# A change to a kernel

A Trainium2 kernel in raw Bass. Each change is traced through the code before it is run; then its result is given, and at the end why.

## The inputs

The reference program's inputs, by name, type and shape:

~~~text
x: float32 [8, 64, 256, 256]
L0_conv_mlp1_w: float32 [192, 64]
L0_conv_mlp1_b: float32 [192]
L0_conv_mlp2_w: float32 [64, 64]
L0_conv_mlp2_b: float32 [64]
L0_conv_sa1_w: float32 [64, 64]
L0_conv_sa2_w: float32 [128, 64]
L0_conv_bn_gamma: float32 [64]
L0_conv_bn_beta: float32 [64]
L1_conv_w1_real: float32 [64, 64, 32, 32]
L1_conv_w1_imag: float32 [64, 64, 32, 32]
L1_conv_w2_real: float32 [64, 64, 32, 32]
L1_conv_w2_imag: float32 [64, 64, 32, 32]
~~~

## The kernel

This version passes the check below. Parts that the changes do not touch are left out, as marked.

~~~python
from contextlib import ExitStack
import concourse.bass as bass
from concourse import mybir
import numpy as np
F32 = mybir.dt.float32
ACT = mybir.ActivationFunctionType
ALU = mybir.AluOpType
AX_X = mybir.AxisListType.X
P = 128
B, C, H, W = 8, 64, 256, 256
M1, M2 = 32, 32
NPIX = H * W
EPS = 1e-5
HALF = H // 2
NS = 4
DIRS = ((0, 1, 2, 3), (2, 3, 0, 1))
TR = 16
NT = H // TR
NQ = B // 2
SP_ = 8
SC = SP_ * W
LAYOUT = ((0, 0, 2), (1, 0, 1), (0, 1, 0), (1, 1, 3))
PITCH = W + 2
# ... lines 24 to 26 left out
KX = 2 * M1
CG = 8
NG = C // CG
# ... lines 30 to 50 left out
    spread = np.stack([1.0 * (p[:, None] == d * C + c[None, :]) for d in range(2)], 1)
# ... lines 52 to 80 left out
def program(nc, x, w1m, b1m, w2m, b2m, sa1, sa2, gamma, beta, wr1, wi1, wr2, wi2, const, out):
    top = ExitStack()
    with top:
        def sem(name):
            return top.enter_context(nc.semaphore(name))
        x1 = nc.dram_tensor("x1_scratch", (NQ, H, 2, C, W), F32, kind="Internal").ap()
        xd = nc.dram_tensor("modes_in", (P, B, 2, KX, M2), F32, kind="Internal").ap()
        yd = nc.dram_tensor("modes_out", (2 * B, KX, M2, C), F32, kind="Internal").ap()
        xd_part = xd.rearrange("(c a) b r k m -> a c b r k m", a=2)
        x_bc = x.rearrange("b c h w -> (b c) (h w)")
        x_rows = x.rearrange("b c h w -> (b c) h w")
        x1_rows = x1.rearrange("q h e c w -> h q e (c w)")
        out_rows = out.rearrange("b c h w -> h (b c) w")
        psum = top.enter_context(nc.psum_tensor("psum", [P, 4096], F32))
        def bank(n, cols=512, parts=P, first=0):
            return psum[first:first + parts, n * 512:n * 512 + cols]
        def sb(ctx, name, shape):
            return ctx.enter_context(nc.sbuf_tensor(name, shape, F32))
        def table(ctx, names):
            t = sb(ctx, "tab_" + "_".join(names), [P, sum(OFF[n][1] for n in names)])
            at, got = 0, {}
            for n in names:
                o, k = OFF[n]
                got[n] = (t[:, at:at + k], const[:, o:o + k])
# ... lines 105 to 117 stand in the diff
            ecol = sb(ph, "ecol", [P, NQ * NT * 2])
            erow = sb(ph, "erow", [P, NQ * 2])
            junk = sb(ph, "junk", [P, W])
            names = ["ident", "group", "chan", "halfones", "ones", "dmask", "spread", "npix"]
            T = table(ph, names)
            ident, group, chan, halfones, ones, dmask, spread, npix = (T[n][0] for n in names)
            w1d = sb(ph, "w1d", [P, 2, C])
            w2d = sb(ph, "w2d", [C, 2, C])
            sa1s = sb(ph, "sa1s", [C, C])
            sa2s = sb(ph, "sa2s", [P, C])
# ... lines 128 to 130 left out
            w1t = sb(ph, "w1t", [C, P])
            w2t = sb(ph, "w2t", [P, 2, C])
            sa1t = sb(ph, "sa1t", [C, C])
            sa2t = sb(ph, "sa2t", [C, P])
            sm = sb(ph, "sm", [P, 32, B])
# ... lines 136 to 140 left out
            soft = sb(ph, "soft", [B, 6, C])
            bart = sb(ph, "bart", [P, B])
# ... lines 143 to 153 stand in the diff
                    with sp.Fori(0, NQ) as q:
                        for t in range(NT):
                            sp.wait_ge(stat_dve, q * NT + t + 1)
                            sp.wait_ge(stat_act, q * NT + t + 1)
                            sp.dma_start(XT[t % NX][:, :],
                                         x_bc[bass.ds(q * P, P), t * TR * W:(t + 1) * TR * W]
                                         ).then_inc(s_x[t % NX], 16)
                @block.gpsimd
                def _(pool):
                    for n in names:
                        pool.dma_start(T[n][0], T[n][1]).then_inc(weights, 16)
                    for j in range(2):
                        pool.dma_start(w1d[:, j, :], w1m[0:P, :]).then_inc(weights, 16)
                        pool.dma_start(w2d[:, j, :], w2m).then_inc(weights, 16)
                        for n, v in enumerate((b2m, gamma, beta)):
                            pool.dma_start(vec[j * C:(j + 1) * C, n:n + 1],
                                           v.rearrange("(p a) -> p a", a=1)).then_inc(weights, 16)
                    pool.dma_start(sa1s[:, :], sa1).then_inc(weights, 16)
                    pool.dma_start(sa2s[:, :], sa2).then_inc(weights, 16)
# ... lines 173 to 178 stand in the diff
                    act.sem_inc(edge_order, 1)
                    with act.Fori(0, NQ) as b:
                        k = 0
                        for t in range(NT):
                            act.wait_ge(s_x[t % NX], b * (NT // NX * 16) + (t // NX + 1) * 16)
                            xt = XT[t % NX][:, :].rearrange("p (r w) -> p r w", w=W)
                            todo = [(xt[:, :, 0], ecol, b * (NT * 2) + t * 2, TR),
                                    (xt[:, :, W - 1], ecol, b * (NT * 2) + t * 2 + 1, TR)]
                            if t == 0:
                                todo.append((xt[:, 0, :], erow, b * 2, W))
                            if t == NT - 1:
                                todo.append((xt[:, TR - 1, :], erow, b * 2 + 1, W))
                            for src, dst, idx, width in todo:
                                act.wait_ge(edge_order, b * (NT * 2 + 2) + k + 1)
                                act.activation(junk[:, 0:width], src, ACT.Copy,
                                               accum_out=dst[:, bass.ds(idx, 1)]).then_inc(edge_order, 1)
# ... lines 195 to 200 stand in the diff
                    for b in range(NQ):
                        for t in range(NT):
                            dve.wait_ge(s_x[t % NX], b * (NT // NX * 16) + (t // NX + 1) * 16)
                            for q in range(8):
                                at = (b * NT + t) * 48 + q * 6
                                last = nc.vector.bn_stats(stats[:, at:at + 6], XT[t % NX][:, q * 512:(q + 1) * 512])
                            last.then_inc(stat_dve, 1)
                        dve.wait_ge(stat_dve, NX + (b + 1) * NT)
                        nc.vector.bn_aggr(raw[:, b, 0:2], stats[:, b * NT * 48:(b + 1) * NT * 48])
                    dve.wait_ge(edge_order, NQ * (NT * 2 + 2) + 1)
# ... lines 211 to 217 stand in the diff
                     "kscale", "A", "mr", "mrb", "Bneg", "Bias", "npsum", "td", "pooled", "pool_copy", "pool_t",
                     "at", "squeeze", "gelu", "excite", "h0", "hmax", "l0", "exps", "esum", "rsum", "bar",
                     "bar_t", "bart", "shift_in", "z", "zb", "mask", "w2s", "shift_out", "cb", "cbr", "rhs",
                     "mats", "wall")
            def at_(name):
                return STEPS.index(name)
            prep = sem("prep")
# ... lines 225 to 238 stand in the diff
                    last.then_inc(prep, 1)
                    pe.wait_ge(prep, at_("group_mean"))
# ... lines 241 to 251 left out
                    for q in range(4):
# ... lines 253 to 258 left out
                        last = nc.tensor.matmul(o, npix[0:1, :], b1r[:, k], start=False, stop=True)
# ... lines 260 to 272 left out
                                     start=True, stop=True).then_inc(prep, 1)
                    pe.wait_ge(prep, at_("shift_out"))
# ... lines 275 to 305 stand in the diff
                                             bank(6 + d, NQ * 6).rearrange("p (b k) -> p k b", k=6))
                    last.then_inc(prep, 1)
                    dve.wait_ge(prep, at_("dev"))
# ... lines 309 to 375 left out
                    v.tensor_tensor(diag[:, :, :], ident[0:C, 0:C].unsqueeze(1).to_broadcast([C, B, C]),
                                    sm[0:C, 6, :].unsqueeze(2).to_broadcast([C, B, C]), ALU.mult).then_inc(prep, 1)
                    dve.wait_ge(prep, at_("td"))
                    for d, (edge, sg) in enumerate(((23, 1.0), (23, -1.0), (22, 1.0), (22, -1.0))):
# ... lines 380 to 385 stand in the diff
                    v.tensor_copy(at[:, :], bank(1, B, C)).then_inc(prep, 1)
                    dve.wait_ge(prep, at_("h0"))
# ... lines 388 to 397 left out
                    dve.wait_ge(prep, at_("bar"))
                    v.tensor_tensor(soft[:, 1, :], soft[:, 3, :], soft[:, 5, :], ALU.mult)
# ... lines 400 to 405 stand in the diff
                    v.tensor_tensor(sm[:, 14, :], sm[:, 13, :], bart[:, :], ALU.mult).then_inc(prep, 1)
                    dve.wait_ge(prep, at_("mask"))
                    v.tensor_tensor(mb[:, :, :], bart[:, :].unsqueeze(2).to_broadcast([P, B, NS]),
                                    dmask.unsqueeze(1).to_broadcast([P, B, NS]), ALU.mult).then_inc(prep, 1)
                    dve.wait_ge(prep, at_("w2s"))
                    v.tensor_tensor(w2s[:, :, :], bank(2).rearrange('p (b c) -> p b c', b=B),
                                    w2t[:, 0, :].unsqueeze(1).to_broadcast([P, B, C]), ALU.mult).then_inc(prep, 1)
                    dve.wait_ge(prep, at_("cb"))
                    v.tensor_scalar(sm[:, 15, :], bank(3, B), vec[:, 0:1], None, ALU.add).then_inc(prep, 1)
# ... lines 415 to 584 stand in the diff
                        dve.wait_ge(sig_done, n + 1)
                        nc.vector.scalar_tensor_tensor(out=G[n % 4][:, :], in0=psum[:, k * SC:(k + 1) * SC],
                                                       scalar=pcur[j][:, 3:4], in1=G[n % 4][:, :],
# ... lines 588 to 598 left out
        KEPT = 1
        x1_kept = [sb(top, f"x1_tile{i}", [P, 2, CG, W]) for i in range(KEPT)]
        ph = ExitStack()
        with ph:
            T = table(ph, ["frow", "fcol", "both", "ident"])
            frow = T["frow"][0].rearrange("p (a m) -> p a m", a=2)
            fcol = T["fcol"][0].rearrange("p (a k m) -> p a k m", a=2, k=2)
            both, ident = T["both"][0], T["ident"][0]
            NX = 4
# ... lines 608 to 611 left out
            part = [sb(ph, f"fwd_part{i}", [P, C // 2]) for i in range(2)]
# ... lines 613 to 624 left out
            RC = 4
# ... lines 626 to 629 left out
            def loaded_by(t):
                return (t // NX + 1) * 32
            with nc.Block() as block:
                @block.sync
                def _(sp):
                    for n in ("frow", "fcol", "both", "ident"):
                        sp.dma_start(*T[n]).then_inc(tab, 16)
                    for t in range(B * NG):
                        c, g = t // NG, t % NG * CG
                        if t >= NX:
                            sp.wait_ge(row_done, 2 * (t - NX + 1))
                            sp.wait_ge(sq_done, 4 * (t - NX + 1))
                        for a in (1, 0):
                            sp.dma_start(XW[t % NX][:, a, :, :].rearrange("p c w -> p (c w)"),
                                         x1_rows[a * P:(a + 1) * P, c // 2, c % 2, g * W:(g + CG) * W]
                                         ).then_inc(loaded[t % NX], 16)
# ... lines 646 to 755 left out
                    def store(c):
                        act.wait_ge(neg_done, c + 1)
                        for half, r, q, w in ((0, 0, 0, 2), (1, 0, 2, 1), (1, 1, 0, 1)):
                            act.dma_start(xd_part[half, :, c, r:r + w, :, :].rearrange("p r k m -> p (r k m)"),
                                          XB[:, q:q + w, :, :].rearrange("p r k m -> p (r k m)")).then_inc(modes_stored, 16)
# ... lines 761 to 856 left out
        ph = ExitStack()
        with ph:
            MC = 2 * P
            XF = 2 * CG * W
            wide = sb(ph, "weights_or_rows", [P, 2 * C * MC])
            mid = sb(ph, "modes_or_terms", [P, 2 * 2 * B * MC])
            low = sb(ph, "mixed_or_halves", [P, 2 * M2 * C])
            WT = [wide[:, i * C * MC:(i + 1) * C * MC].rearrange("p (o m) -> p o m", o=C) for i in range(2)]
# ... lines 865 to 870 stand in the diff
            xm = xd.rearrange("p b r k m -> p (b r) (k m)")
            NCH = KX * M2 // MC // 2
            T = table(ph, ["irow", "icol"])
            irow, icol = T["irow"][0], T["icol"][0]
            NX = NG
            XW = x1_kept + [wide[:, i * XF:(i + 1) * XF].rearrange("p (a c w) -> p a c w", a=2, c=CG)
                            for i in range(NX - KEPT)]
            IN_W0 = KEPT + C * MC // XF
            YA = [low[:, i * M2 * C:(i + 1) * M2 * C].rearrange("p (k c) -> p k c", c=C) for i in range(2)]
            YY = [mid[:, i * 2 * M2 * C:(i + 1) * 2 * M2 * C].rearrange("p (o r k) -> p o r k", r=2, k=M2)
                  for i in range(2)]
            TS = [sb(ph, f"inv_t{i}", [P, W]) for i in range(2)]
            tab, y_loaded = sem("inv_tables"), [sem(f"inv_y_loaded{i}") for i in range(2)]
            loaded = [sem(f"inv_loaded{i}") for i in range(NX)]
            stored = [sem(f"inv_stored{i}") for i in range(NX)]
            y_mean, same_done, cross_done, row_done, row_out, col_done, added = (
                sem("inv_" + n) for n in ("y_mean", "same", "cross", "row", "row_out", "col", "added"))
            NR = C // 2
# ... lines 889 to 892 left out
            def group_at(n):
                return (n + NG - KEPT) % NG * CG
            with nc.Block() as block:
# ... lines 896 to 909 stand in the diff
                    def x_load(t):
                        c, c0 = B - 1 - t // NG, group_at(t % NG)
                        for a in (1, 0):
                            sp.dma_start(XW[t % NX][:, a, :, :].rearrange("p c w -> p (c w)"),
                                         x1_rows[a * P:(a + 1) * P, c // 2, c % 2, c0 * W:(c0 + CG) * W]
                                         ).then_inc(loaded[t % NX], 16)
                    def y_load(i):
# ... lines 917 to 936 stand in the diff
                    pe.sem_inc(mixed, 4)
                    pe.wait_ge(zero, 1)
# ... lines 939 to 945 stand in the diff
                                    for ky in range(M2):
                                        for k in range(4):
# ... lines 948 to 950 left out
                                            last = nc.tensor.matmul(psum[32 * k:32 * k + 2 * B, at:at + C],
# ... lines 952 to 965 left out
                    def cols(n):
# ... lines 967 to 969 left out
                        for a in range(2):
                            last = nc.tensor.matmul(bank(n % 2 * 2 + a), TS[n % 2][:, a * P:(a + 1) * P], icol,
# ... lines 972 to 978 left out
                @block.scalar
                def _(act):
# ... lines 981 to 1000 stand in the diff
                                act.wait_ge(out_act, i * 4 + j * 2 + h + 2 * NCH * s + 3)
                                act.wait_ge(out_dve, i * 4 + j * 2 + h + 2 * NCH * s + 3)
# ... lines 1003 to 1010 left out
                    def same(i, k):
                        act.wait_ge(y_mean, i + 1)
                        if i >= 2:
                            act.wait_ge(row_done, (i - 1) * NR)
# ... lines 1015 to 1020 stand in the diff
                        i = n // NR
# ... lines 1022 to 1028 left out
                def _(dve):
# ... lines 1030 to 1056 left out
                    for n in range(B * NR):
                        i, t, cp = n // NR, n // 4, n % 4
                        xw = XW[t % NX][:, :, 2 * cp:2 * cp + 2, :].rearrange("p a c w -> p a (c w)")
                        if cp == 0 and t >= KEPT:
                            dve.wait_ge(loaded[t % NX], (t // NX + (t % NX >= KEPT)) * 32)
                        dve.wait_ge(col_done, n + 1)
# ... lines 1063 to 1074 stand in the diff
                        for a in range(2):
                            pool.dma_start(out_rows[a * P:(a + 1) * P, c * C + c0:c * C + c0 + CG, :],
                                           XW[t % NX][:, a, :, :]).then_inc(stored[t % NX], 16)
                    for q in range(NX):
                        pool.wait_ge(stored[q], B * NG // NX * 32)
# ... lines 1080 to 1098 left out
~~~

## The check

Each version is built for the chip and then run in the instruction-level simulator with its race detector on. The run must end, and the outputs must be finite and agree with the reference within bounds. A version can fail by a data race, a semaphore race, a deadlock, NaN or inf, wrong values, a read of memory that it has not written, or a refusal by the build. The simulator fills memory that was never written with NaN and refuses most reads of bytes that still belong to an earlier tile. The race detector takes semaphore waits and drains, with what follows from them, as order. Queue order serves between TensorE's matmuls and transposes, except in the row-tile case below; on another engine it does not order a compute instruction's write after an earlier compute instruction's read, whatever the distance. It also counts as data races, when nothing orders them, two engines on one PSUM bank and 32-partition quadrant, reads included; two matmuls from different row tiles of one tiling mode into one bank and quadrant; and two Pool instructions in which different Q7 cores both read or both write the same 16 partitions, the cores being counted from each operand's start partition. A wait on an engine's compute instruction covers its earlier compute instructions. Most reads of SBUF or PSUM bytes last written under another tensor's name are refused, padding included.

## Change 1, to the kernel above

~~~diff
--- before.py
+++ after.py
@@ -105,13 +105,24 @@
                 at += k
             return got
         params = sb(top, "params", [P, B, 4])
-        wall = sb(top, "wall", [P, B, P])
         sums = sb(top, "sums", [P, B * NT])
         mrow = sb(top, "mrow", [1, B * C])
         ph = ExitStack()
         with ph:
             NX = 4
-            XT = [sb(ph, f"stat_x{i}", [P, TR * W]) for i in range(NX)]
+            wall = sb(ph, "wall", [P, B, P])
+            tiles = sb(ph, "tiles", [P, NX * TR * W])
+            XT = [tiles[:, i * TR * W:(i + 1) * TR * W] for i in range(NX)]
+            NU, NV = 6, 4
+            OWN = SP_ + 2
+            TAPS = SP_ + 1
+            U = [sb(ph, f"mix_u{i}", [P, OWN * PITCH]) for i in range(NU)]
+            V = [sb(ph, f"mix_v{i}", [P, TAPS * PITCH]) for i in range(NV)]
+            XC = [tiles[:, i * SC:(i + 1) * SC] for i in range(4)]
+            G = [tiles[:, (4 + i) * SC:(5 + i) * SC] for i in range(4)]
+            one = sb(ph, "one", [P, OWN, 2])
+            wcur = [sb(ph, f"wcur{i}", [P, 2, P]) for i in range(2)]
+            pcur = [sb(ph, f"pcur{i}", [P, 6]) for i in range(2)]
             stats = sb(ph, "stats", [P, NQ * NT * 8 * 6])
             raw = sb(ph, "raw", [P, NQ, 6])
             st = sb(ph, "st", [P, 6, B])
@@ -143,11 +154,11 @@
             diag = sb(ph, "diag", [C, B, C])
             w2s = sb(ph, "w2s", [P, B, C])
             mb = sb(ph, "mb", [P, B, NS])
-            rhs = sb(ph, "rhs", [P, B, NS, C])
+            rhs = stats[:, 0:B * NS * C].rearrange("p (b d o) -> p b d o", b=B, d=NS)
             s_x = [sem(f"stat_loaded{i}") for i in range(NX)]
             stat_dve, stat_act = sem("stat_dve_done"), sem("stat_act_done")
             edge_order = sem("edge_order")
-            weights = sem("weights_loaded")
+            weights, turned = sem("weights_loaded"), sem("weights_turned")
             with nc.Block() as block:
                 @block.sync
                 def _(sp):
@@ -173,6 +184,13 @@
                     pool.dma_start(b1c[:, :], b1m[0:P].rearrange("(p a) -> p a", a=1)).then_inc(weights, 16)
                     pool.dma_start(b1r[:, :], b1m[0:P].rearrange("(a p) -> a p", a=1)).then_inc(weights, 16)
                     pool.wait_ge(weights, 16 * (len(names) + 14))
+                @block.tensor
+                def _(pe):
+                    pe.wait_ge(weights, 16 * (len(names) + 14))
+                    nc.tensor.transpose(bank(0, P, C), w1d[:, 0, :], ident)
+                    nc.tensor.transpose(bank(1, C), w2d[:, :, :].rearrange("p a c -> p (a c)"), ident[0:C, 0:C])
+                    nc.tensor.transpose(bank(2, C, C), sa1s[:, :], ident[0:C, 0:C])
+                    nc.tensor.transpose(bank(3, P, C), sa2s[:, :], ident).then_inc(turned, 1)
                 @block.scalar
                 def _(act):
                     act.sem_inc(stat_act, NX)
@@ -195,6 +213,12 @@
                                 k += 1
                             act.wait_ge(edge_order, b * (NT * 2 + 2) + k + 1)
                             act.sem_inc(stat_act, 1)
+                    act.wait_ge(turned, 1)
+                    act.activation(w1t[:, :], bank(0, P, C), ACT.Copy)
+                    act.activation(w2t[:, 0, :], bank(1, C), ACT.Copy)
+                    act.activation(w2t[:, 1, :], bank(1, C), ACT.Copy)
+                    act.activation(sa1t[:, :], bank(2, C, C), ACT.Copy)
+                    act.activation(sa2t[:, :], bank(3, P, C), ACT.Copy)
                 @block.vector
                 def _(dve):
                     dve.sem_inc(stat_dve, NX)
@@ -211,7 +235,7 @@
                     nc.vector.reduce_sum(raw[:, :, 2:4],
                                          ecol[:, :].rearrange("p (b t e) -> p b e t", t=NT, e=2), axis=AX_X)
                     nc.vector.tensor_copy(raw[:, :, 4:6], erow[:, :].rearrange("p (b e) -> p b e", e=2))
-            STEPS = ("transposes", "evac_w", "spread", "st", "group_mean", "dev", "dev2", "devar", "group_var", "veps",
+            STEPS = ("spread", "st", "group_mean", "dev", "dev2", "devar", "group_var", "veps",
                      "std", "rstd", "nmean", "cdiff", "rdiff", "cdiffr",
                      "rdiffr", "chan_sums", "cs_copy", "bmean", "bmean8", "var_r", "dev_c", "var_rr", "dev_c2",
                      "bvar", "bsum", "absg1", "absg2", "bn_sums", "bveps", "bstd", "brstd", "wbn", "gwbn",
@@ -225,14 +249,66 @@
             r, nmean, mr = sm[:, 6, :], sm[:, 8, :], sm[:, 11, :]
             k1 = col[:, 12:13]
             mean, var = st[:, 0, :], st[:, 1, :]
+            loaded = [sem(f"mix_loaded{i}") for i in range(NU)]
+            stored = [sem(f"mix_stored{i}") for i in range(4)]
+            one_set, batch_ready = sem("mix_one_set"), sem("mix_batch_ready")
+            padded, low_done, up_done, doubled = (sem("mix_" + n) for n in ("padded", "v_low", "v_up", "doubled"))
+            xc_done, sig_done, conv_done = (sem("mix_" + n) for n in ("xc", "sig", "conv"))
+            h_done, o_done = sem("mix_h"), sem("mix_o")
+            NB = H // SP_
+            NI = NQ * NB
+            SHIFT = PITCH + 1
+            x1_out = x1.rearrange("q h e c w -> q (e c) h w")
+            def rows_of(t):
+                return t[:, :].rearrange("p (r w) -> p r w", w=PITCH)
+            def loads_of(n):
+                return 2 if n % NB in (0, NB - 1) else 1
+            def loaded_by(n):
+                return 16 * sum(loads_of(m) for m in range(n % NU, n + 1, NU))
+            later, wall_set, mean_set = sem("mix_later"), sem("mix_wall_set"), sem("mix_mean_set")
             with nc.Block() as block:
+                @block.sync
+                def _(sp):
+                    for n in range(NI):
+                        q, t = n // NB, n % NB
+                        pair, u = slice(q * P, (q + 1) * P), rows_of(U[n % NU])
+                        if n >= NU:
+                            sp.wait_ge(conv_done, n - NU + 1)
+                        r0 = t * SP_ - 1
+                        lo, hi = max(r0, 0), min(r0 + OWN, H)
+                        sp.dma_start(u[:, lo - r0:hi - r0, 1:W + 1],
+                                     x_rows[pair, lo:hi, :]).then_inc(loaded[n % NU], 16)
+                        if t == 0:
+                            sp.dma_start(u[:, 0:1, 1:W + 1], x_rows[pair, 0:1, :]).then_inc(loaded[n % NU], 16)
+                        if t == NB - 1:
+                            sp.dma_start(u[:, OWN - 1:OWN, 1:W + 1], x_rows[pair, H - 1:H, :]
+                                         ).then_inc(loaded[n % NU], 16)
+                    for k in range(4):
+                        sp.wait_ge(stored[k], NI // 4 * 16)
+                @block.gpsimd
+                def _(pool):
+                    nc.gpsimd.memset(one[:, :, :], 1.0).then_inc(one_set, 1)
+                    pool.wait_ge(one_set, 1)
+                    def pad(n):
+                        pool.wait_ge(loaded[n % NU], loaded_by(n))
+                        if n >= 2:
+                            pool.wait_ge(up_done, n - 1)
+                        u = rows_of(U[n % NU])
+                        nc.gpsimd.tensor_tensor(u[:, :, 0:W + 2:W + 1], u[:, :, 1:W + 1:W - 1], one[:, :, :],
+                                                ALU.mult).then_inc(padded, 1)
+                    def up(n):
+                        pool.wait_ge(padded, min(n + 2, NI))
+                        if n >= NV:
+                            pool.wait_ge(conv_done, n - NV + 1)
+                        k = TAPS * PITCH - 1
+                        nc.gpsimd.tensor_copy(V[n % NV][C:P, 0:k], U[n % NU][C:P, SHIFT:SHIFT + k]).then_inc(up_done, 1)
+                    pad(0)
+                    for n in range(NI):
+                        if n + 1 < NI:
+                            pad(n + 1)
+                        up(n)
                 @block.tensor
                 def _(pe):
-                    nc.tensor.transpose(bank(0, P, C), w1d[:, 0, :], ident)
-                    nc.tensor.transpose(bank(1, C), w2d[:, :, :].rearrange("p a c -> p (a c)"), ident[0:C, 0:C])
-                    nc.tensor.transpose(bank(2, C, C), sa1s[:, :], ident[0:C, 0:C])
-                    nc.tensor.transpose(bank(3, P, C), sa2s[:, :], ident).then_inc(prep, 1)
-                    pe.wait_ge(prep, at_("spread"))
                     for d in range(2):
                         last = nc.tensor.matmul(bank(6 + d, NQ * 6), spread[:, d * P:(d + 1) * P],
                                                 raw[:, :, :].rearrange("p b k -> p (b k)"), start=True, stop=True)
@@ -275,31 +351,111 @@
                     nc.tensor.matmul(bank(3, B), w2t[:, :, :].rearrange("p a c -> p (a c)"), sm[:, 14, :],
                                      start=True, stop=True).then_inc(prep, 1)
                     pe.wait_ge(prep, at_("mats"))
-                    for b in range(B):
-                        last = nc.tensor.matmul(psum[:, b * 256:(b + 1) * 256],
+                    def mats_of(b):
+                        return nc.tensor.matmul(psum[:, 2048 + b * 256:2048 + (b + 1) * 256],
                                                 w1d[:, :, :].rearrange("p a c -> p (a c)"),
                                                 rhs[:, b, :, :].rearrange("p d o -> p (d o)"),
                                                 start=True, stop=True)
-                    last.then_inc(prep, 1)
+                    mats_of(0)
+                    mats_of(1).then_inc(prep, 1)
+                    pe.wait_ge(later, 1)
+                    for b in range(2, B):
+                        last = mats_of(b)
+                    last.then_inc(later, 1)
+                    for n in range(NI):
+                        j, k = n // NB % 2, n % 2
+                        if n % NB == 0:
+                            pe.wait_ge(batch_ready, n // NB + 1)
+                        pe.wait_ge(doubled, n + 1)
+                        if n == 1:
+                            pe.wait_ge(later, 3)
+                        if n >= 2:
+                            pe.wait_ge(h_done, n - 1)
+                        taps = (rows_of(U[n % NU]), rows_of(V[n % NV]))
+                        for m in range(2):
+                            for q in range(4):
+                                for e in range(2):
+                                    r0 = 1 - m + q * 2
+                                    last = nc.tensor.matmul(bank(k * 4 + q, 512, C, e * C),
+                                                            wcur[j][:, e, m * C:(m + 1) * C],
+                                                            taps[e][:, r0:r0 + 2, m:m + W],
+                                                            start=(m == 0), stop=(m == 1))
+                        last.then_inc(conv_done, 1)
                 @block.scalar
                 def _(act):
+                    def low(n):
+                        act.wait_ge(padded, n + 1)
+                        if n >= NV:
+                            act.wait_ge(conv_done, n - NV + 1)
+                        k = TAPS * PITCH
+                        nc.scalar.activation(V[n % NV][0:C, 0:k], U[n % NU][C:P, 0:k], ACT.Copy).then_inc(low_done, 1)
+                    def centre(n):
+                        j = n // NB % 2
+                        if n == 0:
+                            act.wait_ge(mean_set, 1)
+                        elif n % NB == 0:
+                            act.wait_ge(batch_ready, n // NB + 1)
+                        act.wait_ge(loaded[n % NU], loaded_by(n))
+                        if n >= 4:
+                            act.wait_ge(o_done, n - 3)
+                        nc.scalar.activation(XC[n % 4][:, :].rearrange("p (r w) -> p r w", w=W),
+                                             rows_of(U[n % NU])[:, 1:SP_ + 1, 1:W + 1],
+                                             ACT.Identity, bias=pcur[j][:, 4:5]).then_inc(xc_done, 1)
+                    def gate(n):
+                        j = n // NB % 2
+                        if n % NB == 0:
+                            act.wait_ge(batch_ready, n // NB + 1)
+                        act.wait_ge(xc_done, n + 1)
+                        if n >= 4:
+                            act.wait_ge(stored[n % 4], n // 4 * 16)
+                        nc.scalar.activation(G[n % 4][:, :], XC[n % 4][:, :], ACT.Sigmoid,
+                                             bias=pcur[j][:, 1:2], scale=pcur[j][:, 0:1]).then_inc(sig_done, 1)
+                    def store(n):
+                        q, y0 = n // NB, n % NB * SP_
+                        act.wait_ge(o_done, n + 1)
+                        act.dma_start(x1_out[q:q + 1, :, y0:y0 + SP_, :].rearrange("b p r w -> (b p) r w"),
+                                      G[n % 4][:, :].rearrange("p (r w) -> p r w", w=W)).then_inc(stored[n % 4], 16)
                     act.wait_ge(prep, at_("std"))
                     act.activation(sm[:, 5, :], sm[:, 4, :], ACT.Sqrt).then_inc(prep, 1)
                     act.wait_ge(prep, at_("bstd"))
                     act.activation(col[:, 3:4], col[:, 2:3], ACT.Sqrt).then_inc(prep, 1)
+                    low(0)
                     act.wait_ge(prep, at_("gelu"))
                     act.activation(gt[:, :], bank(2, B, C), ACT.Gelu).then_inc(prep, 1)
                     act.wait_ge(prep, at_("exps"))
                     act.activation(soft[:, 3:5, :], soft[:, 1:3, :], ACT.Exp).then_inc(prep, 1)
+                    centre(0)
+                    for n in range(1, 3):
+                        low(n)
+                        centre(n)
+                    gate(0)
+                    for n in range(NI):
+                        if n >= 1:
+                            store(n - 1)
+                        if n + 1 < NI:
+                            gate(n + 1)
+                        if n + 3 < NI:
+                            centre(n + 3)
+                            low(n + 3)
+                    store(NI - 1)
                 @block.vector
                 def _(dve):
                     v = nc.vector
-                    dve.wait_ge(prep, at_("evac_w"))
-                    v.tensor_copy(w1t[:, :], bank(0, P, C))
-                    v.tensor_copy(w2t[:, 0, :], bank(1, C))
-                    v.tensor_copy(w2t[:, 1, :], bank(1, C))
-                    v.tensor_copy(sa1t[:, :], bank(2, C, C))
-                    v.tensor_copy(sa2t[:, :], bank(3, P, C)).then_inc(prep, 1)
+                    def take(q, j):
+                        nc.vector.tensor_copy(wcur[j][:, :, :], wall[:, 2 * q:2 * q + 2, :])
+                        for e in range(2):
+                            h = slice(e * C, (e + 1) * C)
+                            b = q * 2 + e
+                            if q > 0:
+                                nc.vector.tensor_scalar(pcur[j][h, 4:5], params[h, b, 2:3], -1.0, None, ALU.mult)
+                            last = nc.vector.tensor_copy(pcur[j][h, 0:4], params[h, b, :])
+                        last.then_inc(batch_ready, 1)
+                    def double(n):
+                        dve.wait_ge(xc_done, n + 1)
+                        dve.wait_ge(low_done, n + 1)
+                        dve.wait_ge(up_done, n + 1)
+                        k = TAPS * PITCH - 1
+                        nc.vector.tensor_copy(U[n % NU][C:P, 0:k], U[n % NU][0:C, SHIFT:SHIFT + k]).then_inc(doubled, 1)
                     dve.wait_ge(prep, at_("st"))
                     for d in range(2):
                         last = v.tensor_copy(st[:, :, d::2],
@@ -380,6 +536,10 @@
                         last = v.scalar_tensor_tensor(out=td[:, d, :], in0=sm[:, edge, :], scalar=sg,
                                                       in1=sm[:, 31, :], op0=ALU.mult, op1=ALU.add)
                     last.then_inc(prep, 1)
+                    for e in range(2):
+                        h = slice(e * C, (e + 1) * C)
+                        last = v.tensor_scalar(pcur[0][h, 4:5], params[h, e, 2:3], -1.0, None, ALU.mult)
+                    last.then_inc(mean_set, 1)
                     dve.wait_ge(prep, at_("pool_copy"))
                     v.tensor_copy(asb[:, :], psum[0:B, 0:C]).then_inc(prep, 1)
                     dve.wait_ge(prep, at_("at"))
@@ -400,6 +560,7 @@
                     v.tensor_tensor(soft[:, 2, :], soft[:, 4, :], soft[:, 5, :], ALU.mult).then_inc(prep, 1)
                     dve.wait_ge(prep, at_("bart"))
                     v.tensor_copy(bart[:, :], bank(0, B)).then_inc(prep, 1)
+                    double(0)
                     dve.wait_ge(prep, at_("z"))
                     v.tensor_scalar(sm[:, 13, :], bank(1, B), b1c[:, :], None, ALU.add).then_inc(prep, 1)
                     dve.wait_ge(prep, at_("zb"))
@@ -415,170 +576,30 @@
                     dve.wait_ge(prep, at_("cbr"))
                     v.tensor_tensor(params[:, 0:B, 3], sm[:, 15, :], r, ALU.mult).then_inc(prep, 1)
                     dve.wait_ge(prep, at_("rhs"))
-                    for b in range(B):
-                        last = v.tensor_tensor(rhs[:, b, :, :], w2s[:, b, :].unsqueeze(1).to_broadcast([P, NS, C]),
+                    def rhs_of(b):
+                        return v.tensor_tensor(rhs[:, b, :, :], w2s[:, b, :].unsqueeze(1).to_broadcast([P, NS, C]),
                                                mb[:, b, :].unsqueeze(2).to_broadcast([P, NS, C]), ALU.mult)
-                    last.then_inc(prep, 1)
-                    dve.wait_ge(prep, at_("wall"))
-                    mats = psum[:, 0:B * 256].rearrange("p (b d o) -> p b d o", b=B, d=NS)
-                    for b in range(B):
+                    rhs_of(0)
+                    rhs_of(1).then_inc(prep, 1)
+                    for b in range(2, B):
+                        last = rhs_of(b)
+                    last.then_inc(later, 1)
+                    mats = psum[:, 2048:2048 + B * 256].rearrange("p (b d o) -> p b d o", b=B, d=NS)
+                    def wall_of(b0, b1):
                         for half, slot, d in LAYOUT:
                             h = slice(half * C, (half + 1) * C)
-                            v.tensor_scalar(wall[h, b, slot * C:(slot + 1) * C], mats[h, b, d, :],
-                                            sm[h, 6, b:b + 1], None, ALU.mult)
-        ph = ExitStack()
-        with ph:
-            NU, NV = 6, 4
-            OWN = SP_ + 2
-            TAPS = SP_ + 1
-            U = [sb(ph, f"mix_u{i}", [P, OWN * PITCH]) for i in range(NU)]
-            V = [sb(ph, f"mix_v{i}", [P, TAPS * PITCH]) for i in range(NV)]
-            XC = [sb(ph, f"centred{i}", [P, SC]) for i in range(4)]
-            G = [sb(ph, f"gated{i}", [P, SC]) for i in range(4)]
-            one = sb(ph, "one", [P, OWN, 2])
-            wcur = [sb(ph, f"wcur{i}", [P, 2, P]) for i in range(2)]
-            pcur = [sb(ph, f"pcur{i}", [P, 6]) for i in range(2)]
-            loaded = [sem(f"mix_loaded{i}") for i in range(NU)]
-            stored = [sem(f"mix_stored{i}") for i in range(4)]
-            one_set, batch_ready = sem("mix_one_set"), sem("mix_batch_ready")
-            padded, low_done, up_done, doubled = (sem("mix_" + n) for n in ("padded", "v_low", "v_up", "doubled"))
-            xc_done, sig_done, conv_done = (sem("mix_" + n) for n in ("xc", "sig", "conv"))
-            h_done, o_done = sem("mix_h"), sem("mix_o")
-            NB = H // SP_
-            NI = NQ * NB
-            SHIFT = PITCH + 1
-            x1_out = x1.rearrange("q h e c w -> q (e c) h w")
-            def rows_of(t):
-                return t[:, :].rearrange("p (r w) -> p r w", w=PITCH)
-            def loads_of(n):
-                return 2 if n % NB in (0, NB - 1) else 1
-            def loaded_by(n):
-                return 16 * sum(loads_of(m) for m in range(n % NU, n + 1, NU))
-            with nc.Block() as block:
-                @block.sync
-                def _(sp):
-                    for n in range(NI):
-                        q, t = n // NB, n % NB
-                        pair, u = slice(q * P, (q + 1) * P), rows_of(U[n % NU])
-                        if n >= NU:
-                            sp.wait_ge(conv_done, n - NU + 1)
-                        r0 = t * SP_ - 1
-                        lo, hi = max(r0, 0), min(r0 + OWN, H)
-                        sp.dma_start(u[:, lo - r0:hi - r0, 1:W + 1],
-                                     x_rows[pair, lo:hi, :]).then_inc(loaded[n % NU], 16)
-                        if t == 0:
-                            sp.dma_start(u[:, 0:1, 1:W + 1], x_rows[pair, 0:1, :]).then_inc(loaded[n % NU], 16)
-                        if t == NB - 1:
-                            sp.dma_start(u[:, OWN - 1:OWN, 1:W + 1], x_rows[pair, H - 1:H, :]
-                                         ).then_inc(loaded[n % NU], 16)
-                    for k in range(4):
-                        sp.wait_ge(stored[k], NI // 4 * 16)
-                @block.gpsimd
-                def _(pool):
-                    nc.gpsimd.memset(one[:, :, :], 1.0).then_inc(one_set, 1)
-                    pool.wait_ge(one_set, 1)
-                    def pad(n):
-                        pool.wait_ge(loaded[n % NU], loaded_by(n))
-                        if n >= 2:
-                            pool.wait_ge(up_done, n - 1)
-                        u = rows_of(U[n % NU])
-                        nc.gpsimd.tensor_tensor(u[:, :, 0:W + 2:W + 1], u[:, :, 1:W + 1:W - 1], one[:, :, :],
-                                                ALU.mult).then_inc(padded, 1)
-                    def up(n):
-                        pool.wait_ge(padded, min(n + 2, NI))
-                        if n >= NV:
-                            pool.wait_ge(conv_done, n - NV + 1)
-                        k = TAPS * PITCH - 1
-                        nc.gpsimd.tensor_copy(V[n % NV][C:P, 0:k], U[n % NU][C:P, SHIFT:SHIFT + k]).then_inc(up_done, 1)
-                    pad(0)
-                    for n in range(NI):
-                        if n + 1 < NI:
-                            pad(n + 1)
-                        up(n)
-                @block.tensor
-                def _(pe):
-                    for n in range(NI):
-                        j, k = n // NB % 2, n % 2
-                        if n % NB == 0:
-                            pe.wait_ge(batch_ready, n // NB + 1)
-                        pe.wait_ge(doubled, n + 1)
-                        if n >= 2:
-                            pe.wait_ge(h_done, n - 1)
-                        taps = (rows_of(U[n % NU]), rows_of(V[n % NV]))
-                        for m in range(2):
-                            for q in range(4):
-                                for e in range(2):
-                                    r0 = 1 - m + q * 2
-                                    last = nc.tensor.matmul(bank(k * 4 + q, 512, C, e * C),
-                                                            wcur[j][:, e, m * C:(m + 1) * C],
-                                                            taps[e][:, r0:r0 + 2, m:m + W],
-                                                            start=(m == 0), stop=(m == 1))
-                        last.then_inc(conv_done, 1)
-                @block.scalar
-                def _(act):
-                    def low(n):
-                        act.wait_ge(padded, n + 1)
-                        if n >= NV:
-                            act.wait_ge(conv_done, n - NV + 1)
-                        k = TAPS * PITCH
-                        nc.scalar.activation(V[n % NV][0:C, 0:k], U[n % NU][C:P, 0:k], ACT.Copy).then_inc(low_done, 1)
-                    def centre(n):
-                        j = n // NB % 2
-                        if n % NB == 0:
-                            act.wait_ge(batch_ready, n // NB + 1)
-                        act.wait_ge(loaded[n % NU], loaded_by(n))
-                        if n >= 4:
-                            act.wait_ge(o_done, n - 3)
-                        nc.scalar.activation(XC[n % 4][:, :].rearrange("p (r w) -> p r w", w=W),
-                                             rows_of(U[n % NU])[:, 1:SP_ + 1, 1:W + 1],
-                                             ACT.Identity, bias=pcur[j][:, 4:5]).then_inc(xc_done, 1)
-                    def gate(n):
-                        j = n // NB % 2
-                        if n % NB == 0:
-                            act.wait_ge(batch_ready, n // NB + 1)
-                        act.wait_ge(xc_done, n + 1)
-                        if n >= 4:
-                            act.wait_ge(stored[n % 4], n // 4 * 16)
-                        nc.scalar.activation(G[n % 4][:, :], XC[n % 4][:, :], ACT.Sigmoid,
-                                             bias=pcur[j][:, 1:2], scale=pcur[j][:, 0:1]).then_inc(sig_done, 1)
-                    def store(n):
-                        q, y0 = n // NB, n % NB * SP_
-                        act.wait_ge(o_done, n + 1)
-                        act.dma_start(x1_out[q:q + 1, :, y0:y0 + SP_, :].rearrange("b p r w -> (b p) r w"),
-                                      G[n % 4][:, :].rearrange("p (r w) -> p r w", w=W)).then_inc(stored[n % 4], 16)
-                    for n in range(3):
-                        centre(n)
-                        low(n)
-                    gate(0)
-                    for n in range(NI):
-                        if n >= 1:
-                            store(n - 1)
-                        if n + 1 < NI:
-                            gate(n + 1)
-                        if n + 3 < NI:
-                            centre(n + 3)
-                            low(n + 3)
-                    store(NI - 1)
-                @block.vector
-                def _(dve):
-                    def take(q, j):
-                        for e in range(2):
-                            h = slice(e * C, (e + 1) * C)
-                            b = q * 2 + e
-                            nc.vector.tensor_copy(wcur[j][:, e, :], wall[:, b, :])
-                            nc.vector.tensor_copy(pcur[j][h, 0:4], params[h, b, :])
-                            last = nc.vector.tensor_scalar(pcur[j][h, 4:5], params[h, b, 2:3], -1.0, None, ALU.mult)
-                        last.then_inc(batch_ready, 1)
-                    def double(n):
-                        dve.wait_ge(xc_done, n + 1)
-                        dve.wait_ge(low_done, n + 1)
-                        dve.wait_ge(up_done, n + 1)
-                        k = TAPS * PITCH - 1
-                        nc.vector.tensor_copy(U[n % NU][C:P, 0:k], U[n % NU][0:C, SHIFT:SHIFT + k]).then_inc(doubled, 1)
+                            last = v.tensor_tensor(wall[h, b0:b1, slot * C:(slot + 1) * C], mats[h, b0:b1, d, :],
+                                                   sm[h, 6, b0:b1].unsqueeze(2).to_broadcast([C, b1 - b0, C]), ALU.mult)
+                        return last
+                    dve.wait_ge(prep, at_("wall"))
+                    wall_of(0, 2).then_inc(wall_set, 1)
+                    dve.wait_ge(wall_set, 1)
                     take(0, 0)
+                    dve.wait_ge(later, 2)
+                    wall_of(2, B).then_inc(later, 1)
                     dve.wait_ge(batch_ready, 1)
-                    for n in range(2):
-                        double(n)
+                    dve.wait_ge(later, 3)
+                    double(1)
                     for n in range(NI):
                         q, j, k = n // NB, n // NB % 2, n % 2
                         dve.wait_ge(conv_done, n + 1)
@@ -865,6 +886,7 @@
             XM = [mid[:, i * 2 * B * MC:(i + 1) * 2 * B * MC].rearrange("p (b m) -> p b m", m=MC) for i in range(2)]
             YS = [low[:, i * M2 * C:(i + 1) * M2 * C] for i in range(2)]
             w_loaded = [sem(f"mode_loaded{i}") for i in range(2)]
+            p_loaded = [sem(f"mode_weights{i}") for i in range(2)]
             y_stored = [sem(f"mode_stored{i}") for i in range(2)]
             mixed, out_act, out_dve, zero = sem("mode_mixed"), sem("mode_out_act"), sem("mode_out_dve"), sem("mode_zero")
             views = [[a.rearrange("i o x y -> i o (x y)") for a in pair] for pair in ((wr1, wi1), (wr2, wi2))]
@@ -896,14 +918,11 @@
                 @block.sync
                 def _(sp):
                     for s in range(2):
-                        with sp.Fori(0, NCH // 2) as i:
-                            for j in range(2):
-                                sp.wait_ge(mixed, (i * 2 + j) * 2 + 2 * NCH * s + 2)
-                                cw = i * 2 + j
-                                sp.dma_start(WT[j][0:P:2, :, :],
-                                             views[s][0][:, :, bass.ds(cw * MC, MC)]).then_inc(w_loaded[j], 16)
-                                pos = cw * MC if s == 0 else cw * (-MC) + (KX * M2 - MC)
-                                sp.dma_start(XM[j][:, :, :], xm[:, :, bass.ds(pos, MC)]).then_inc(w_loaded[j], 16)
+                        for cw in range(NCH):
+                            j = cw % 2
+                            sp.wait_ge(mixed, 2 * (s * NCH + cw) + 2)
+                            pos = cw * MC if s == 0 else KX * M2 - MC - cw * MC
+                            sp.dma_start(XM[j][:, :, :], xm[:, :, pos:pos + MC]).then_inc(w_loaded[j], 16)
                         if s == 0:
                             for n in ("irow", "icol"):
                                 sp.dma_start(*T[n]).then_inc(tab, 16)
@@ -917,20 +936,21 @@
                         if i >= 2:
                             sp.wait_ge(same_done, PIECES * (i - 1))
                             sp.wait_ge(cross_done, 4 * (i - 1))
+                        if i == 1:
+                            for j in range(2):
+                                sp.wait_ge(y_stored[j], 2 * NCH * 64 + 16)
                         c = B - 1 - i
                         sp.dma_start(YA[i % 2][:, :, :], yd[2 * c:2 * c + 2, :, :, :].rearrange("q k m c -> (q k) m c")
                                      ).then_inc(y_loaded[i % 2], 16)
                     sp.wait_ge(mixed, 2 * 2 * NCH + 2)
                     for t in range(KEPT, IN_W0):
                         x_load(t)
-                    for j in range(2):
-                        sp.wait_ge(y_stored[j], 2 * NCH * 64 + 16)
-                    y_load(0)
+                    sp.wait_ge(mixed, 4 * NCH + 4)
                     for t in range(IN_W0, B * NG):
                         if t >= NX:
                             sp.wait_ge(stored[t % NX], t // NX * 32)
                         x_load(t)
-                        if t % NG == NG - 1 and t // NG + 1 < B:
+                        if t == IN_W0 or t % NG == 3 and 0 < t // NG < B - 1:
                             y_load(t // NG + 1)
                 @block.tensor
                 def _(pe):
@@ -939,7 +959,8 @@
                     for s in range(2):
                         with pe.Fori(0, NCH // 2) as i:
                             for j in range(2):
-                                pe.wait_ge(w_loaded[j], i * 48 + NCH // 2 * 48 * s + 48)
+                                pe.wait_ge(w_loaded[j], i * 16 + NCH // 2 * 16 * s + 16)
+                                pe.wait_ge(p_loaded[j], i * 32 + NCH // 2 * 32 * s + 32)
                                 for h in range(2):
                                     pe.wait_ge(out_act, i * 4 + j * 2 + h + 2 * NCH * s + 1)
                                     pe.wait_ge(out_dve, i * 4 + j * 2 + h + 2 * NCH * s + 1)
@@ -981,20 +1002,10 @@
                     act.sem_inc(out_act, 2)
                     for j in range(2):
                         act.sem_inc(y_stored[j], 16)
-                    def imag(s, cw, j):
-                        act.dma_start(WT[j][1:P:2, :, :], views[s][1][:, :, bass.ds(cw * MC, MC)]
-                                      ).then_inc(w_loaded[j], 16)
-                    imag(0, 0, 0)
-                    imag(0, 1, 1)
                     def mode_body(s, i, final):
                         for j in range(2):
                             for h in range(2):
                                 act.wait_ge(mixed, i * 4 + j * 2 + h + 2 * NCH * s + 5)
-                                if h == 1:
-                                    if not final:
-                                        imag(s, i * 2 + j + 2, j)
-                                    elif s == 0:
-                                        imag(1, j, j)
                                 act.wait_ge(y_stored[h], (i * 2 + j) * 64 + NCH * 64 * s + 16)
                                 nc.scalar.activation(YS[h][:, 0:1024], psum[:, h * 2048:h * 2048 + 1024],
                                                      ACT.Copy).then_inc(out_act, 1)
@@ -1015,6 +1026,10 @@
                         o = slice(k * PC, (k + 1) * PC)
                         nc.scalar.activation(YY[i % 2][:, o, 0, :], YA[i % 2][:, :, o].rearrange("p k c -> p c k"),
                                              ACT.Copy).then_inc(same_done, 1)
+                    for j in range(2):
+                        act.wait_ge(y_stored[j], 2 * NCH * 64 + 16)
+                    act.dma_start(YA[0][:, :, :], yd[2 * B - 2:2 * B, :, :, :].rearrange("q k m c -> (q k) m c")
+                                  ).then_inc(y_loaded[0], 16)
                     for k in range(PIECES):
                         same(0, k)
                     for n in range(B * NR):
@@ -1063,12 +1078,18 @@
                         nc.vector.tensor_tensor(xw, xw, psum[:, n % 2 * 1024:n % 2 * 1024 + 1024]
                                                 .rearrange("p (a k) -> p a k", a=2), ALU.add).then_inc(added, 1)
                         if i + 1 < B:
-                            if n % NR == 6:
+                            if n % NR == 7:
                                 mean(i + 1)
                             if n % NR in CROSS_AT:
                                 cross(i + 1, *CROSS_AT[n % NR])
                 @block.gpsimd
                 def _(pool):
+                    for n in range(2 * NCH):
+                        s, cw, j = n // NCH, n % NCH, n % 2
+                        pool.wait_ge(mixed, 2 * n + 2)
+                        for part in range(2):
+                            pool.dma_start(WT[j][part:P:2, :, :], views[s][part][:, :, cw * MC:(cw + 1) * MC]
+                                           ).then_inc(p_loaded[j], 16)
                     for t in range(B * NG):
                         c, c0 = B - 1 - t // NG, group_at(t % NG)
                         pool.wait_ge(added, 4 * (t + 1))
~~~

### Trace

1. Hunks in order.
- `wall`, `tiles`, `U`, `V`, `one`, `wcur` and `pcur` move into the first phase. `XT`, `XC` and `G` become slices of `tiles`.
- `rhs` becomes a view of `stats`; sem `turned` is new.
- Block 1 gains four PE transposes (banks 0-3) and five ACT evacuations.
- `STEPS` loses two names.
- The mix block merges into the prep block, with sems `later`, `wall_set`, `mean_set`.
- Mats move to PSUM columns 2048-4095.
- `low(0)`, `centre(0)` and `double(0)` move into the prep chain. `wall_of` replaces the `tensor_scalar` loop.
- Last phase: weight DMAs go to Pool under `p_loaded`. `XM` loads are unrolled, `y_load(0)` goes to ACT, the other y loads are rescheduled, and `mean` moves from 6 to 7.

2. Does it fit? Bytes per partition:
- Top: 128+512+2048 = 2688.
- `wall` 4096, `tiles` 65536, `U` 6*10320 = 61920, `V` 4*9288 = 37152: 171392 so far.
- `one`, `wcur`, `pcur` 2176 and `stats` 12288: 185856.
- `raw`, `st`, `ecol`, `erow`, `junk` about 1856; weights and their transposes 3328; `sm`, `soft`, `bart`, `diag`, `w2s`, `mb` 6816: about 197856.

Usable is about 212992, which leaves about 15 KB for the tables and the small unseen tiles. The visible tables (`ident` 512, `spread` 1024, others of similar size) suggest a few KB. The total cannot be closed exactly, but the margin is wide.

3. Views. `XC` takes columns 0-8191 and `G` 8192-16383 of the 16384 in `tiles`. `rhs` needs 8*4*64 = 2048 of the 4*16*48 = 3072 in `stats`. Each alias stays under one tensor name, so no read crosses names. The last readers of `XT` and `stats` are in block 1.

4. Does the block end order anything? PE now reads `raw`, `w1t` and the rest without the removed `at_("spread")` wait, which used to cover the DVE writes of `raw`. In the passing code, the last `wall` writes and `mats` reads carried no increment. The next block's SP and Pool wrote `U` and `V` over the freed phase memory with no wait on DVE. `wall` was also read back by DVE with no wait. Those passed only if the block end drains and joins the engines, so `raw` and the ACT copies are covered here too.

5. Block 1 transposes. PE waits `weights` at 16*(8+14), the same number Pool uses. ACT waits `turned` 1, and PE's earlier transposes are covered because matmuls complete in order. Nothing else uses banks 0-3 there. ACT may read PSUM, and the shapes match: [C,P], [P,C] twice, [C,C], [C,P].

6. Prep counts. `spread` is index 0 and its matmuls increment to 1; `st` waits 1. At the tail, `rhs_of(1)` gives `at_("mats")` and `mats_of(1)` gives `at_("wall")`. Both names lose exactly the increments that were removed.

7. Sem `later`: DVE raises it to 1 after `rhs_of(7)`. PE waits 1, runs b=2..7 and raises it to 2. DVE waits 2, then `wall_of(2, B)` raises it to 3. Both engines wait 3 (PE at n=1). Each increment follows a wait on the one before, so no wait can be met by a different increment.

8. PSUM banks. Mats 0 and 1 share bank 4; mats 2..7 use banks 5, 6 and 7. `wall_of(0, 2)` reads bank 4 while PE writes banks 5-7. Conv 0 writes banks 0-3 while `wall_of(2, B)` reads 5-7. Does conv 0 meet an older reader of banks 0-3? `batch_ready` 1 comes after DVE's `bank(3, B)` read and the whole prep chain. Conv 1 writes banks 4-7 after `later` 3. No shared bank is left unordered.

9. `wall_of` operands: one PSUM input, and a broadcast SBUF input from `sm[h, 6, b0:b1]` with shape [64, nb, 64] on the same partition half. Reading several PSUM banks in one instruction is allowed by the Trainium skill's advanced engine details. `take(0, 0)` reads `wall[:, 0:2]` after `wall_set` 1. Later takes follow DVE's own `later` 3.

10. Is `pcur[0]` column 4 valid? It reads `params[h, e, 2:3]` after `at_("td")`; the writer of column 2 is in the lines left out. If that writer precedes `diag`, the wait on `diag`'s increment covers it. `take(0, 0)` writes only columns 0:4, disjoint from ACT's bias reads of column 4. `centre(0)` waits `mean_set`.

11. Can the new prep order deadlock? `low(0)` needs `padded` 1, which depends only on loads and on Pool's own memset of `one`. `double(0)` needs `xc_done` 1 (`centre(0)`, after Exp, with Exp before `bart`), `low_done` 1, and `up_done` 1 (pad(1), then up(0)). `low(2)` needs `padded` 3, and pad(2) needs `up_done` 1. `gate(0)` waits `batch_ready` 1, which DVE reaches with no further ACT work. `double(1)` needs `xc_done` 2, `low_done` 2 and `up_done` 2, all issued before `gate(0)`. The cycle does not form.

12. WAR on `U`: `double(0)` overwrites `U[0][C:P]` only after centre, low and up have read it. SP reuses a slot at n=6 after `conv_done` 1, which implies `doubled` 1.

13. Mode phase: NCH = 4. SP and Pool wait `mixed` at 2, 4, 6, ..., 16. PE adds 4 first and then 2 per unit, so unit 2 waits for unit 0 to finish. Per slot, `w_loaded` reaches 64 and `p_loaded` 128; PE's last waits (i=1, s=1) are 16+32+16 = 64 and 32+64+32 = 128. Both weight DMAs must land in full, and the next pair on that sem is issued only after the unit is consumed.

14. Row loads: slots 1..4 lie in `WT[0]`, guarded by `mixed` 18 (unit 6 finished, 4+14). Slots 5..7 lie in `WT[1]`, guarded by 20 (unit 7 finished). The removed `y_stored` wait before them is replaced by 20.

15. y loads: ACT loads `YA[0]` after both `y_stored` reach 8*64+16 = 528. SP loads `YA[1]` at t=5 after the same waits inside `y_load(1)`. Then t = 11, 19, ..., 51 give i = 2..7, none missing. SP's increment of `y_loaded[0]` for i=2 follows `same_done` and `cross_done` of i=0, which needed ACT's 16. The two sources are ordered.

16. Could SP stall a needed y load? `y_load(i+1)` sits after `x_load(8i+3)`, which needs batch i-1's tile 3 stored. DVE needs it at row 7 of batch i, when batch i-1 has been fully added and Pool can store it. This is live.

17. `mean` at 7: `CROSS_AT` and ACT's positions for `same` are left out. If one lay at or before row 7 ahead of work `mean` needs, it would block; no printed line shows that.

18. Weighing: no race, stall or illegal operand follows from the printed lines. The riskiest new access is PE's conv 1 over banks 4-7 beside DVE's `wall` reads, closed by `pe.wait_ge(later, 3)`. What remains is unseen: the `params` column 2 writer, the `mean` position and the exact space. The forecast is that it passes.

Verdict before the run: it passes the check (chance of passing: 83 in 100).

### Result

The version passed the check. It also gave the right result on a Trainium2 chip.

## Why change 1 passed

A near version failed with a data race:

~~~text
RaceCondition: Single-core race (core 0)
WRITE(weights_or_rows) without proper synchronization with prior op WRITE(weights_or_rows) that updates mode_weights1 to 112, but this WRITE only waited on mode_weights1 >= 96. Both are SDMA packets (numbered per (queue, engine) ring, over the whole run, in the order their producers registered them): prior is packets on SWDGE queue 0 (qPoolDynamic) engines 0,1,2,3,4,5,6,7,8,9,10,11,12,13,14,15 (#36 on engine 0); current is packets on HWDGE queue of SP (qSPDynamicHW) engines 0,1,2,3,4,5,6,7,8,9,10,11,12,13,14,15 (#350 on engine 0): different DMA queues, and nothing but a waited semaphore orders [cut]
[cut]
~~~

From that version to this one:

~~~diff
--- before.py
+++ after.py
@@ -946,4 +946,5 @@
                     for t in range(KEPT, IN_W0):
                         x_load(t)
+                    sp.wait_ge(mixed, 4 * NCH + 4)
                     for t in range(IN_W0, B * NG):
                         if t >= NX:
~~~

The easiest place to break is the reuse of `wide` by row loads. `XF` = 4096 and `C * MC` = 16384, so slots 1 to 4 lie in `WT[0]` and slots 5 to 7 in `WT[1]`. SP's `sp.wait_ge(mixed, 2 * 2 * NCH + 2)` is 18: the initial 4 plus 2 for each of units 0 to 6. That frees `WT[0]` only. Unit 7 still uses `WT[1]`, and its two weight DMAs, now issued by Pool, raise `p_loaded[1]` from 96 to 112 and 128.

The added line `sp.wait_ge(mixed, 4 * NCH + 4)` waits for 20. PE reaches it only after waiting for `p_loaded[1]` 128 and finishing unit 7.

The near version lacks this line. Its message names a Pool SWDGE write taking `mode_weights1` to 112 and an SP write into `weights_or_rows` covered only to 96. Likely these are unit 7's first weight DMA and `x_load(5)`; 96 is what PE awaited for unit 5, implied by 18. In the original kernel, both `y_stored` waits at 528 stood before these loads and implied the end of unit 7.

The deciding rule comes from the message ("nothing but a waited semaphore orders" different DMA queues); the Trainium skill's DMA page agrees.

The trace in hindsight. Step 14 decided it: 18 frees slots 1 to 4, 20 frees slots 5 to 7, and 20 replaces the removed `y_stored` wait.

One detail is false. Step 11 says `xc_done` 2, `low_done` 2 and `up_done` 2 are "all issued before `gate(0)`". Only the first two are ACT's; `up_done` 2 comes from Pool's `up(1)`, which waits for `padded` 3 and no ACT work, so the absence of a cycle stands.

The other counts hold when recounted: 197856 bytes before tables and the small unseen tiles, waits 64 and 128, 528, and y loads at t = 11 to 51.

Steps 2, 10 and 17 rested on left-out lines, and step 4 inferred the block join. The pass settles their doubts on space, the `params` writer, the join and `mean` for this version.

To carry over. When weight loads move to another DMA queue and a wait before the reuse of their buffer is removed, check for each half of the buffer that the remaining semaphore value implies its last load has landed and been consumed.
